# A change to a kernel

A Trainium2 kernel in Tile for eight cores. Each change is traced through the code before it is run; then its result is given, and at the end why.

## The kernel

This version passes the check below. Parts that the changes do not touch are left out, as marked.

~~~python
import contextlib
from concourse import mybir
import concourse.bass as bass
from concourse import masks
ALL = ("core_a", "core_b", "hbm")
F32 = mybir.dt.float32
BF16 = mybir.dt.bfloat16
AF = mybir.ActivationFunctionType
ALU = mybir.AluOpType
ET = mybir.EngineType
NCORE = 8
N = 4096
D = 128
R = N // NCORE
T = R // 128
KT = N // 128
HD = 32
NE = 8
# ... lines 19 to 24 stand in the diff
    return {
        "x": (ALL, None),
        "adj": (ALL, None),
        "L0_gnn_spatial_x": (ALL, None),
    }
def kernel(tc, ins, outs):
    nc = tc.nc
    groups = [list(range(NCORE))]
    out = outs[0][:]
    x_d, adj_d, sp_d = ins["x"][:], ins["adj"][:], ins["L0_gnn_spatial_x"][:]
    st = contextlib.ExitStack()
    with st:
        const = st.enter_context(tc.sbuf_pool(name="const", bufs=1))
        big = st.enter_context(tc.sbuf_pool(name="big", bufs=1))
        work = st.enter_context(tc.sbuf_pool(name="work", bufs=1))
        s0 = tc.sbuf_pool(name="s0", bufs=1)
        s0p = s0.__enter__()
        pid_v = nc.vector.partition_id()
        HC0 = 2048
        A = [[s0p.tile([128, HC0], BF16, name=f"A{t}_{j}") for j in range(2)] for t in range(T)]
        xz = [s0p.tile([128, T, D], BF16, name=f"xz{c}") for c in range(2)]
# ... lines 46 to 49 left out
        for j in range(2):
            nc.sync.dma_start(out=A[0][j][:], in_=adj_d[0:128, j * HC0:(j + 1) * HC0])
        for c, src in enumerate((x_d, sp_d)):
            nc.scalar.dma_start(out=xz[c][:], in_=src.rearrange("(t p) f -> p t f", p=128))
        Wfs = const.tile([128, 2, D], BF16, name="Wfs")
        for c, n in enumerate(("L0_gnn_W_f", "L0_gnn_W_s")):
            nc.scalar.dma_start(out=Wfs[:, c, :], in_=ins[n][:])
        for t in range(1, T):
            for j in range(2):
                nc.sync.dma_start(out=A[t][j][:], in_=adj_d[t * 128:(t + 1) * 128, j * HC0:(j + 1) * HC0])
        rows = const.tile([8, D], BF16, name="rows")
        nc.sync.dma_start(out=rows[0:1, :], in_=ins["L0_gnn_b_f"][:].unsqueeze(0))
        nc.sync.dma_start(out=rows[1:2, :], in_=ins["L0_gnn_b_s"][:].unsqueeze(0))
        nc.sync.dma_start(out=rows[2:5, :], in_=ins["L1_gnn_bqkv"][:].rearrange("(c f) -> c f", c=3))
        nc.sync.dma_start(out=rows[5:6, :], in_=ins["L1_gnn_bout"][:].unsqueeze(0))
        nc.sync.dma_start(out=rows[6:8, :], in_=ins["L0_gnn_W_att"][:].rearrange("(c p) o -> c (p o)", p=128))
        sc = const.tile([128, 2], BF16, name="sc")
        nc.sync.dma_start(out=sc[:, 0:1], in_=ins["L0_gnn_b_att"][:].unsqueeze(0).to_broadcast([128, 1]))
        nc.sync.dma_start(out=sc[:, 1:2], in_=ins["L1_gnn_graph_bias"][:].rearrange("a b c -> a (b c)").to_broadcast([128, 1]))
        Ug = const.tile([128, 3, D], BF16, name="Ug")
        Vg = const.tile([128, 3, D], BF16, name="Vg")
        brow = const.tile([1, 3, D], BF16, name="brow")
        for gi, g in enumerate(("i", "c", "o")):
            nc.sync.dma_start(out=Ug[:, gi, :], in_=ins[f"L0_ffn_U_{g}"][:])
            nc.sync.dma_start(out=Vg[:, gi, :], in_=ins[f"L0_ffn_V_{g}"][:])
            nc.sync.dma_start(out=brow[:, gi, :], in_=ins[f"L0_ffn_b_{g}"][:].unsqueeze(0))
        Wqkv = cload(nc.sync, "Wqkv", [128, 3 * D], ins["L1_gnn_Wqkv"][:])
        Wout = cload(nc.sync, "Wout", [128, D], ins["L1_gnn_Wout"][:])
        W1 = cload(nc.sync, "W1", [128, NE, 256], ins["L1_ffn_W1"][:].rearrange("e d h -> d e h"))
        W2 = cload(nc.sync, "W2", [128, NE, 2, D], ins["L1_ffn_W2"][:].rearrange("e (p c) d -> p e c d", c=2))
        b1r = cload(nc.sync, "b1r", [NE, 256], ins["L1_ffn_b1"][:])
        b2 = cload(nc.sync, "b2", [NE, D], ins["L1_ffn_b2"][:])
        Wg = cload(nc.sync, "Wg", [128, NE], ins["L1_ffn_Wg"][:])
        bgr = const.tile([1, 2, NE], BF16, name="bgr")
        nc.sync.dma_start(out=bgr[:, 0, :], in_=ins["L1_ffn_bg"][:].unsqueeze(0))
        nc.sync.dma_start(out=bgr[:, 1, :], in_=ins["L1_ffn_bias"][:].unsqueeze(0))
        identf = const.tile([128, 128], F32, name="identf")
        masks.make_identity(nc, identf[:])
        ident = const.tile([128, 128], BF16, name="ident")
        nc.vector.tensor_copy(ident[:], identf[:])
        onesb = const.tile([128, 128], BF16, name="onesb")
        nc.vector.memset(onesb[:], 1.0)
        epsd = const.tile([128, 2], F32, name="epsd")
        nc.vector.memset(epsd[:, 0:1], 1e-9)
        nc.vector.memset(epsd[:, 1:2], 1e-5)
        nc.scalar.preload_act_table_set(LNEXP)
        onesf = const.tile([128, 128], F32, name="onesf")
        nc.vector.memset(onesf[:], 1.0)
        avgb = const.tile([128, 128], BF16, name="avgb")
        nc.vector.memset(avgb[:], 1.0 / D)
        cenf = const.tile([128, 128], F32, name="cenf")
        nc.vector.tensor_scalar(cenf[:], identf[:], -1.0 / D, None, op0=ALU.add)
        cenb = const.tile([128, 128], BF16, name="cenb")
        nc.vector.tensor_copy(cenb[:], cenf[:])
        cenh = const.tile([128, 128], BF16, name="cenh")
        nc.vector.tensor_scalar(cenh[:], cenf[:], 0.5, None, op0=ALU.mult)
        AT = big.tile([128, KT, R], BF16, name="AT")
        E = [big.tile([128, 4, R], BF16, name=f"E{g}") for g in range(KT // 4)]
        x1T = big.tile([128, R], F32, name="x1T")
        xTb = big.tile([128, R], BF16, name="xTb")
        halo_in = big.tile([128, 8, W], BF16, name="halo_in")
        xe = big.tile([128, W + R], BF16, name="xe")
        vmask = const.tile([1, 9, W], BF16, name="vmask")
# ... lines 113 to 118 stand in the diff
            for t in range(T):
                nc.vector.bn_stats(st6[:, t, :], xz[0][:, t, :])
                nc.vector.bn_aggr(mv[:, t, :], st6[:, t, :])
            lnv = work.tile([128, T], F32, name="lnv")
            nc.scalar.activation(lnv[:], mv[:, :, 1], AF.Ln, bias=epsd[:, 1:2])
            rs0 = work.tile([128, T], F32, name="rs0")
            nc.scalar.activation(rs0[:], lnv[:], AF.Exp, scale=-0.5)
            xn0 = s0p.tile([128, T, D], BF16, name="xn0")
            for t in range(T):
                nc.vector.tensor_scalar(xn0[:, t, :], xz[0][:, t, :], mv[:, t, 0:1], rs0[:, t:t + 1],
                                        op0=ALU.subtract, op1=ALU.mult)
            zw_ps = []
            for c, src in enumerate((xn0, xz[1])):
                tp = pst.tile([128, 2 * R], BF16, name="tp")
                for t in range(T):
                    nc.tensor.transpose(tp[:, t * 128:(t + 1) * 128], src[:, t, :], ident[:])
                srcT = s0p.tile([128, R], BF16, name=f"srcT{c}")
                nc.scalar.copy(srcT[:], tp[:, 0:R])
                zp = ps.tile([128, T, D], F32, name=f"zw{c}")
# ... lines 138 to 140 left out
            tp = pst.tile([128, 2 * R], BF16, name="tp")
            for t in range(T):
                nc.tensor.transpose(tp[:, t * 128:(t + 1) * 128], xz[0][:, t, :], ident[:])
            nc.scalar.copy(xTb[:], tp[:, 0:R])
            deg_ps = ps.tile([128, T], F32, name="deg_ps")
            for t in range(T):
                for g in range(KT // 8):
                    tp = pst.tile([128, 2 * R], BF16, name="tp")
                    for i in range(8):
                        k = g * 8 + i
                        nc.tensor.transpose(tp[:, i * 128:(i + 1) * 128],
                                            A[t][k // 16][:, (k % 16) * 128:(k % 16 + 1) * 128], ident[:])
                    dst = AT[:, g * 8:(g + 1) * 8, t * 128:(t + 1) * 128]
                    src = tp.rearrange("p (k q) -> p k q", k=8)
                    if g % 2 == 0:
                        nc.vector.tensor_copy(dst, src)
                    else:
                        nc.scalar.copy(dst, src)
# ... lines 159 to 166 stand in the diff
            zall = [s0p.tile([128, NCORE, T, D], BF16, name=f"zall{c}") for c in range(2)]
            for c in range(2):
                nc.vector.tensor_tensor(z[c][:], zw_ps[c][:], dinv[:].unsqueeze(2).to_broadcast([128, T, D]), op=ALU.mult)
            with tc.collective(replica_groups=groups, shared_outs=[zall[0][:], zall[1][:]], sems=2) as cc:
                for c in range(2):
                    inc = cc.remote_dma_broadcast_einops(zall[c].rearrange("p r t f -> p r (t f)"), z[c].rearrange("p t f -> p (t f)"),
                                                         remote_sem=cc.sems[c], repeat="R p f -> S p R f")
                    cc.wait_inc(cc.sems[c], inc, acquire=[zall[c][:]])
            c_ps = ps.tile([128, 8], F32, name="deg_ps")
            rowsf = const.tile([8, D], F32, name="rowsf")
            nc.vector.tensor_copy(rowsf[:], rows[:])
            nc.tensor.transpose(c_ps[:], rowsf[:], identf[0:8, 0:8])
            nc.vector.tensor_copy(cols[:], c_ps[:])
            wattb = const.tile([128, 2, 128], BF16, name="wattb")
            for c in range(2):
                nc.vector.tensor_scalar(wattb[:, c, :], onesf[:], cols[:, 6 + c:7 + c], None, op0=ALU.mult)
            scf = const.tile([128, 2], F32, name="scf")
            nc.vector.tensor_copy(scf[:], sc[:])
            hba = const.tile([128, 1], F32, name="hba")
            nc.vector.tensor_scalar(hba[:], sc[:, 0:1], 0.5, None, op0=ALU.mult)
            Us = const.tile([128, 3, D], BF16, name="Us")
            Vs = const.tile([128, 3, D], BF16, name="Vs")
            bs = const.tile([1, 3, D], BF16, name="bs")
            for gi, su in enumerate((0.5, 1.0, 0.5)):
                nc.vector.tensor_scalar(Us[:, gi, :], Ug[:, gi, :], su, None, op0=ALU.mult)
                nc.vector.tensor_scalar(Vs[:, gi, :], Vg[:, gi, :], su * 0.5, None, op0=ALU.mult)
                nc.vector.tensor_scalar(bs[:, gi, :], brow[:, gi, :], su, None, op0=ALU.mult)
# ... lines 194 to 196 left out
            nc.vector.tensor_copy(vrow[:, 0:W], vmask.rearrange("o r w -> o (r w)")[:, bass.ds(pid_v * W, W)])
            nc.vector.memset(halo[:, 0, :], 0.0)
            b1 = const.tile([128, 2, NE], F32, name="b1")
            b1f = const.tile([NE, 256], F32, name="b1f")
            nc.vector.tensor_copy(b1f[:], b1r[:])
            b1_ps = ps.tile([128, 2, NE], F32, name="deg_ps")
            for c in range(2):
                nc.tensor.transpose(b1_ps[:, c, :], b1f[:, c::2], identf[0:8, 0:8])
            nc.vector.tensor_copy(b1[:], b1_ps[:])
            bgs = const.tile([1, NE], F32, name="bgs")
            nc.vector.tensor_add(bgs[:], bgr[:, 0, :], bgr[:, 1, :])
            Wgf = const.tile([128, NE], F32, name="Wgf")
            nc.vector.tensor_copy(Wgf[:], Wg[:])
            dg = work.tile([128, T, 128], F32, name="dg")
            nc.vector.tensor_tensor(dg[:], identf[:].unsqueeze(1).to_broadcast([128, T, 128]),
                                    dinv[:].unsqueeze(2).to_broadcast([128, T, 128]), op=ALU.mult)
            db_ps = ps.tile([128, R], F32, name="deg_ps")
            nc.tensor.matmul(db_ps[:], onesf[:], dg.rearrange("p t q -> p (t q)"), start=True, stop=True)
            dbc = work.tile([128, R], F32, name="dbc")
            nc.scalar.copy(dbc[:], db_ps[:])
            m_ps = [ps.tile([128, R], F32, name=f"m{c}") for c in range(2)]
            H = [work.tile([128, R], BF16, name=f"H{c}") for c in range(2)]
            with tc.manual_schedule(engines={ET.PE, ET.DVE, ET.Activation}):
                a_ps = ps.tile([128, R], F32, name="zw0")
                xc_ps = ps.tile([128, R], F32, name="zw1")
                nc.scalar.preload_act_table_set(EXPTANH)
                for c in range(2):
                    for k in range(KT):
                        nc.tensor.matmul(m_ps[c][:], zall[c][:, k // T, k % T, :], AT[:, k, :],
                                         start=(k == 0), stop=(k == KT - 1))
                    if c == 0:
                        nc.tensor.matmul(xc_ps[:], cenb[:], xTb[:], start=True, stop=False)
                    if c == 1:
                        nc.tensor.matmul(a_ps[:], wattb[:, 0, :], H[0][:], start=True, stop=False)
                        nc.tensor.matmul(xc_ps[:], cenh[:], H[0][:], start=False, stop=False)
                    m = work.tile([128, R], BF16, name=f"msg{c}")
                    nc.vector.tensor_mul(m[:], m_ps[c][:], dbc[:])
                    nc.vector.tensor_scalar(H[c][:], m[:], cols[:, c:c + 1], 0.0, op0=ALU.add, op1=ALU.max)
                nc.tensor.matmul(a_ps[:], wattb[:, 1, :], H[1][:], start=False, stop=True)
                nc.tensor.matmul(xc_ps[:], cenh[:], H[1][:], start=False, stop=False)
                ta = work.tile([128, R], BF16, name="ta")
                nc.scalar.activation(ta[:], a_ps[:], AF.Tanh, scale=0.5, bias=hba[:])
                nc.scalar.preload_act_table_set(LNEXP)
                df = work.tile([128, R], BF16, name="df")
                nc.vector.tensor_sub(df[:], H[0][:], H[1][:])
                sm = work.tile([128, R], F32, name="sm")
                nc.vector.tensor_add(sm[:], H[0][:], H[1][:])
                t2 = work.tile([128, R], BF16, name="t2")
                nc.vector.tensor_mul(t2[:], df[:], ta[:])
# ... lines 246 to 264 stand in the diff
        late = st.enter_context(tc.sbuf_pool(name="late", bufs=1))
# ... lines 266 to 275 stand in the diff
            nc.vector.tensor_copy(halo[:, 1:, :], halo_in[:])
            nc.vector.tensor_copy(xe[:, 0:W], halo.rearrange("p r w -> p (r w)")[:, bass.ds(pid_v * W, W)])
            xc2 = ps1.tile([128, R], F32, name="xc2")
            def preload(s):
                g_ig = ps.tile([128, 2, B], F32, name="g_ig")
                g_o = ps.tile([128, B], F32, name="g_o")
                sl = slice(s, s + (B - 1) * L + 1, L)
                tgt = (g_ig[:, 0, :], g_ig[:, 1, :], g_o[:])
                for gi in range(3):
                    nc.tensor.matmul(tgt[gi], Us[:, gi, :], xe[:, sl], start=(gi != 1), stop=False, skip_group_check=True)
                for gi in range(3):
                    nc.tensor.matmul(tgt[gi], bs[:, gi, :], vrow[:, sl], start=False, stop=(s == 0), skip_group_check=True)
                return g_ig, g_o, tgt
            nxt = preload(0)
            Hp = HC = None
            for s in range(W + L):
                g_ig, g_o, tgt = nxt
                if s > 0:
                    for gi in range(3):
                        nc.tensor.matmul(tgt[gi], Vs[:, gi, :], Hp, start=False, stop=True, skip_group_check=True)
                if s + 1 < W + L:
                    nxt = preload(s + 1)
                if s == 1:
                    nc.tensor.matmul(xc2[:], cenf[:], x1T[:], start=True, stop=False, skip_group_check=True)
                tg = rec.tile([128, 2, B], F32, name="tg")
                nc.scalar.activation(tg[:], g_ig[:], AF.Tanh)
                to = rec.tile([128, B], F32, name="to")
                nc.scalar.activation(to[:], g_o[:], AF.Tanh)
                C = ps1.tile([128, B], F32, name="C")
                if s > 0:
                    u = rec.tile([128, B], F32, name="u")
                    nc.vector.scalar_tensor_tensor(u[:], tg[:, 0, :], 1.0, tg[:, 1, :], op0=ALU.add, op1=ALU.mult)
                    nc.vector.tensor_add(C[:], u[:], HC[:])
                else:
# ... lines 310 to 321 stand in the diff
                    nc.scalar.activation(ex[:], AT[:, k, :], AF.Exp, scale=scf[:, 1:2])
                    mk = rec.tile([128, R], BF16, name="mk")
                    nc.gpsimd.tensor_scalar(mk[:], AT[:, k, :], 0.0, 0.0, op0=ALU.is_equal, op1=ALU.is_equal)
                    nc.vector.tensor_mul(E[k // 4][:, k % 4, :], ex[:], mk[:])
                if s == W + L - 2:
                    nc.scalar.preload_act_table_set(EXPTANH)
            nc.scalar.preload_act_table_set(LNEXP)
# ... lines 329 to 339 stand in the diff
        attn = big.tile([128, R], BF16, name="attn")
        Wc = const.tile([128, D], BF16, name="Wc")
        cbo = const.tile([128, 1], F32, name="cbo")
# ... lines 343 to 363 stand in the diff
                    s_ps = ps.tile([128, 2, R], F32, name="s_ps")
                    for i in range(2):
                        h = hp * 2 + i
                        nc.tensor.matmul(s_ps[:, i, :], KTt[k // T][h * HD:(h + 1) * HD, (k % T) * 128:(k % T + 1) * 128],
# ... lines 368 to 374 stand in the diff
                for hp in range(2):
                    p = pp.tile([128, 2, R], BF16, name="p")
                    nc.scalar.activation(p[:], cur[hp][:], AF.Exp)
                    pm = pp.tile([128, 2, R], BF16, name="pm")
# ... lines 379 to 385 stand in the diff
                    hs = slice(h * HD, (h + 1) * HD)
                    nc.tensor.matmul(num[hs, :], Vt[k // T][:, k % T, hs], pms[h // 2][:, h % 2, :], start=(k == 0), stop=(k == KT - 1), skip_group_check=True)
# ... lines 388 to 476 stand in the diff
        nc.sync.dma_start(out=out.rearrange("(r t p) f -> p r t f", r=NCORE, p=128), in_=o_all.rearrange("p r (t f) -> p r t f", t=T))
~~~

## The check

Each version is built for the chip and then run in the instruction-level simulator with its race detector on. The run must end, and the outputs must be finite and agree with the reference within bounds. A version can fail by a data race, a semaphore race, a deadlock, NaN or inf, wrong values, a read of memory that it has not written, or a refusal by the build. The simulator fills memory that was never written with NaN and refuses most reads of bytes that still belong to an earlier tile. Tile gives a tile its slot at its first write; tiles of one tag take their slots in the order in which the code first writes them, while other ready work may be reordered; a deadlock over slots is found when the kernel is built. The race detector takes semaphore waits and drains, with what follows from them, as order. Queue order serves between TensorE's matmuls and transposes, except in the row-tile case below; on another engine it does not order a compute instruction's write after an earlier compute instruction's read, whatever the distance. It also counts as data races, when nothing orders them, two engines on one PSUM bank and 32-partition quadrant, reads included; two matmuls from different row tiles of one tiling mode into one bank and quadrant; and two Pool instructions in which different Q7 cores both read or both write the same 16 partitions, the cores being counted from each operand's start partition. A wait on an engine's compute instruction covers its earlier compute instructions. Most reads of SBUF or PSUM bytes last written under another tensor's name are refused, padding included.

## Change 1, to the kernel above

~~~diff
--- before.py
+++ after.py
@@ -19,6 +19,11 @@
 L = 8
 B = R // L
 W = 28
+TOL = 2.0 ** -8
+MW = 520
+I32 = mybir.dt.int32
+BL = 32
+FORCE = False
 LNEXP = "natural_log_exp_and_others"
 EXPTANH = "exp_and_others"
 def input_shard_spec():
@@ -113,6 +118,19 @@
         vrow = const.tile([1, W + R], BF16, name="vrow")
         halo = big.tile([128, 9, W], BF16, name="halo")
         cols = const.tile([128, 8], F32, name="cols")
+        def layer_norm_tail(xc, v_ps, outs_, bias=0.0):
+            sq = work.tile([128, R], BF16, name="sq")
+            nc.scalar.activation(sq[:], xc, AF.Square, bias=bias)
+            nc.tensor.matmul(v_ps, avgb[:], sq[:], start=True, stop=True)
+            lv = work.tile([128, R], F32, name="lv")
+            nc.scalar.activation(lv[:], v_ps, AF.Ln, bias=epsd[:, 1:2])
+            rstd = work.tile([128, R], F32, name="rstd")
+            nc.scalar.activation(rstd[:], lv[:], AF.Exp, scale=-0.5)
+            for o in outs_:
+                if isinstance(bias, float):
+                    nc.vector.tensor_mul(o, xc, rstd[:])
+                else:
+                    nc.vector.scalar_tensor_tensor(o, xc, bias, rstd[:], op0=ALU.add, op1=ALU.mult)
         with tc.psum_pool(name="ps0t", bufs=3) as pst, tc.psum_pool(name="ps0", bufs=1) as ps:
             st6 = work.tile([128, T, 6], F32, name="st6")
             mv = work.tile([128, T, 2], F32, name="mv")
@@ -159,8 +177,10 @@
                 for k in range(KT):
                     nc.tensor.matmul(deg_ps[:, t:t + 1], AT[:, k, t * 128:(t + 1) * 128], onesb[:, 0:1],
                                      start=(k == 0), stop=(k == KT - 1))
+            degs = work.tile([128, T], F32, name="degs")
             lnd = work.tile([128, T], F32, name="lnd")
             nc.scalar.activation(lnd[:], deg_ps[:], AF.Ln, bias=epsd[:, 0:1])
+            nc.vector.tensor_copy(degs[:], deg_ps[:])
             dinv = work.tile([128, T], F32, name="dinv")
             nc.scalar.activation(dinv[:], lnd[:], AF.Exp, scale=-0.5)
             z = [s0p.tile([128, T, D], BF16, name=f"z{c}") for c in range(2)]
@@ -246,19 +266,6 @@
                 nc.tensor.matmul(xc_ps[:], cenh[:], t2[:], start=False, stop=True)
                 nc.vector.tensor_add(sm[:], sm[:], t2[:])
                 nc.vector.scalar_tensor_tensor(x1T[:], sm[:], 0.5, xTb[:], op0=ALU.mult, op1=ALU.add)
-                def layer_norm_tail(xc, v_ps, outs_, bias=0.0):
-                    sq = work.tile([128, R], BF16, name="sq")
-                    nc.scalar.activation(sq[:], xc, AF.Square, bias=bias)
-                    nc.tensor.matmul(v_ps, avgb[:], sq[:], start=True, stop=True)
-                    lv = work.tile([128, R], F32, name="lv")
-                    nc.scalar.activation(lv[:], v_ps, AF.Ln, bias=epsd[:, 1:2])
-                    rstd = work.tile([128, R], F32, name="rstd")
-                    nc.scalar.activation(rstd[:], lv[:], AF.Exp, scale=-0.5)
-                    for o in outs_:
-                        if isinstance(bias, float):
-                            nc.vector.tensor_mul(o, xc, rstd[:])
-                        else:
-                            nc.vector.scalar_tensor_tensor(o, xc, bias, rstd[:], op0=ALU.add, op1=ALU.mult)
                 layer_norm_tail(xc_ps[:], a_ps[:], [xe[:, W:]])
                 nc.scalar.preload_act_table_set(EXPTANH)
         s0.__exit__(None, None, None)
@@ -266,10 +273,19 @@
         with tc.collective(replica_groups=groups, shared_outs=[halo_in[:]], sems=1) as cc:
             inc = cc.remote_dma_broadcast_einops(halo_in[:], xe[:, R:R + W], remote_sem=cc.sems[0], repeat="R p f -> S p R f")
             cc.wait_inc(cc.sems[0], inc, acquire=[halo_in[:]])
+        x1a = late.tile([128, NCORE, R], F32, name="x1a")
+        with tc.collective(replica_groups=groups, shared_outs=[x1a[:]], sems=1) as cc:
+            inc = cc.remote_dma_broadcast_einops(x1a[:], x1T[:], remote_sem=cc.sems[0], repeat="R p f -> S p R f")
+            cc.wait_inc(cc.sems[0], inc, acquire=[x1a[:]])
         Hall = big.tile([128, B, L], BF16, name="Hall")
+        Hst = big.tile([128, B], BF16, name="Hst")
+        Cst = big.tile([128, 2, B], F32, name="Cst")
+        okc = big.tile([128, 8], F32, name="okc")
         x2T = big.tile([128, R], F32, name="x2T")
-        xn2 = big.tile([128, R], BF16, name="xn2")
-        xn2a = late.tile([128, NCORE, R], BF16, name="xn2a")
+        xn2m = big.tile([128, MW], BF16, name="xn2m")
+        xn2 = xn2m[:, 0:R]
+        xn2am = late.tile([128, NCORE, MW], BF16, name="xn2am")
+        xn2a = xn2am[:, :, 0:R]
         with tc.psum_pool(name="ps_rec", bufs=2) as ps, tc.psum_pool(name="ps_rec1", bufs=1) as ps1, \
                 tc.sbuf_pool(name="rec", bufs=3) as rec, \
                 tc.manual_schedule(engines={ET.PE, ET.DVE, ET.Activation}):
@@ -310,12 +326,14 @@
                     nc.vector.scalar_tensor_tensor(C[:], tg[:, 0, :], 1.0, tg[:, 1, :], op0=ALU.add, op1=ALU.mult)
                 tcn = ps1.tile([128, B], F32, name="tcn")
                 nc.scalar.activation(tcn[:], C[:], AF.Tanh, scale=0.5)
-                Hn = Hall[:, :, s - W] if s >= W else rec.tile([128, B], BF16, name="Hn")[:]
+                Hn = Hall[:, :, s - W] if s >= W else Hst[:] if s == W - 1 else rec.tile([128, B], BF16, name="Hn")[:]
                 nc.vector.scalar_tensor_tensor(Hn, to[:], 1.0, tcn[:], op0=ALU.add, op1=ALU.mult)
                 if s < W + L - 1:
                     HC = rec.tile([128, B], F32, name="HC")
                     nc.vector.scalar_tensor_tensor(HC[:], Hn, 0.5, C[:], op0=ALU.mult, op1=ALU.mult)
                 Hp = Hn
+                if s == W - 1 or s == W + L - 1:
+                    nc.vector.tensor_copy(Cst[:, (s - W + 1) // L, :], C[:])
                 k = s - 2
                 if 0 <= k < KT:
                     ex = rec.tile([128, R], BF16, name="ex")
@@ -329,11 +347,23 @@
             Hf = Hall.rearrange("p b l -> p (b l)")
             nc.tensor.matmul(xc2[:], cenh[:], Hf, start=False, stop=True, skip_group_check=True)
             v2 = ps1.tile([128, R], F32, name="v2")
-            layer_norm_tail(xc2[:], v2[:], [xn2[:]])
+            layer_norm_tail(xc2[:], v2[:], [xn2])
+            dd = work.tile([128, 2, B], F32, name="dd")
+            nc.vector.tensor_sub(dd[:, 0, 1:], Hst[:, 1:], Hall[:, 0:B - 1, L - 1])
+            nc.vector.tensor_sub(dd[:, 1, 1:], Cst[:, 0, 1:], Cst[:, 1, 0:B - 1])
+            nc.vector.tensor_mul(dd[:, :, 1:], dd[:, :, 1:], dd[:, :, 1:])
+            nc.vector.tensor_scalar(dd[:, :, 1:], dd[:, :, 1:], TOL * TOL, None, op0=ALU.is_le)
+            msg = xn2m[:, R:MW]
+            nc.vector.tensor_copy(msg[:, 0:1], Hst[:, 0:1])
+            nc.vector.tensor_copy(msg[:, 1:2], Hall[:, B - 1, L - 1:L])
+            msgf = msg[:, 2:8].bitcast(F32)
+            nc.vector.tensor_copy(msgf[:, 0:1], Cst[:, 0, 0:1])
+            nc.vector.tensor_copy(msgf[:, 1:2], Cst[:, 1, B - 1:B])
+            nc.vector.tensor_reduce(msgf[:, 2:3], dd[:, :, 1:], axis=mybir.AxisListType.XY, op=ALU.add)
             nc.vector.scalar_tensor_tensor(x2T[:], Hf, 0.5, x1T[:], op0=ALU.mult, op1=ALU.add)
-        with tc.collective(replica_groups=groups, shared_outs=[xn2a[:]], sems=1) as cc:
-            inc = cc.remote_dma_broadcast_einops(xn2a[:], xn2[:], remote_sem=cc.sems[0], repeat="R p f -> S p R f")
-            cc.wait_inc(cc.sems[0], inc, acquire=[xn2a[:]])
+        with tc.collective(replica_groups=groups, shared_outs=[xn2am[:]], sems=1) as cc:
+            inc = cc.remote_dma_broadcast_einops(xn2am[:], xn2m[:], remote_sem=cc.sems[0], repeat="R p f -> S p R f")
+            cc.wait_inc(cc.sems[0], inc, acquire=[xn2am[:]])
         QT = big.tile([128, R], BF16, name="QT")
         KTt = [late.tile([128, R], BF16, name=f"KTt{r}") for r in range(NCORE)]
         Vt = [late.tile([128, T, D], BF16, name=f"Vt{r}") for r in range(NCORE)]
@@ -343,21 +373,188 @@
         x3T = big.tile([128, R], F32, name="x3T")
         xn3 = big.tile([128, R], BF16, name="xn3")
         xn3f = big.tile([128, R], F32, name="xn3f")
+        o_all = late.tile([128, NCORE, T * D], BF16, name="o_all")
+        okr = big.tile([1, 4], F32, name="okr")
+        o_own = big.tile([128, T, D], BF16, name="o_own")
+        acc = big.tile([128, T, D], F32, name="acc")
+        def post_attention(ps):
+            fin = ps.tile([128, 2, R], F32, name="s_ps")
+            xc3 = ps.tile([128, 2, R], F32, name="s_ps")
+            nc.tensor.matmul(xc3[:, 0, :], cenf[:], x2T[:], start=True, stop=False)
+            nc.tensor.matmul(fin[:, 1, 0:1], cenf[:], cols[:, 5:6], start=True, stop=True)
+            nc.vector.tensor_copy(cbo[:], fin[:, 1, 0:1])
+            nc.tensor.matmul(xc3[:, 0, :], Wc[:], attn[:], start=False, stop=True)
+            nc.tensor.matmul(fin[:, 0, :], Wout[:], attn[:], start=True, stop=True)
+            layer_norm_tail(xc3[:, 0, :], xc3[:, 1, :], [xn3[:], xn3f[:]], bias=cbo[:])
+            nc.vector.scalar_tensor_tensor(x3T[:], fin[:, 0, :], cols[:, 5:6], x2T[:], op0=ALU.add, op1=ALU.add)
+        def moe():
+            with tc.psum_pool(name="ps_g", bufs=1) as psg, tc.psum_pool(name="ps_h", bufs=4) as psh, tc.psum_pool(name="ps_y", bufs=2) as psy, \
+                    tc.sbuf_pool(name="moe", bufs=4) as mo:
+                hs_ = {}
+                def first(e):
+                    for c in range(2):
+                        h_ps = psh.tile([128, R], F32, name="h_ps")
+                        nc.tensor.matmul(h_ps[:], W1[:, e, c::2], xn3[:], start=True, stop=True)
+                        hh = mo.tile([128, R], BF16, name=f"hh{c}")
+                        nc.scalar.activation(hh[:], h_ps[:], AF.Relu, bias=b1[:, c, e:e + 1])
+                        hs_[e, c] = hh
+                first(0)
+                lg_ps = psg.tile([128, T, NE], F32, name="g_ps")
+                for t in range(T):
+                    nc.tensor.matmul(lg_ps[:, t, :], xn3f[:, t * 128:(t + 1) * 128], Wgf[:], start=True, stop=False)
+                    nc.tensor.matmul(lg_ps[:, t, :], onesf[0:1, :], bgs[:], start=False, stop=True)
+                lg = work.tile([128, T, NE], F32, name="lg")
+                nc.vector.tensor_copy(lg[:], lg_ps[:])
+                top = work.tile([128, T, 8], F32, name="top")
+                for t in range(T):
+                    nc.vector.max(top[:, t, :], lg[:, t, :])
+                dm = work.tile([128, T], F32, name="dm")
+                nc.vector.tensor_sub(dm[:], top[:, :, 1], top[:, :, 0])
+                ed = work.tile([128, T], F32, name="ed")
+                nc.scalar.activation(ed[:], dm[:], AF.Exp)
+                w1 = work.tile([128, T], F32, name="w1")
+                nc.vector.tensor_scalar(w1[:], ed[:], 1.0, None, op0=ALU.add)
+                nc.vector.reciprocal(w1[:], w1[:])
+                w2 = work.tile([128, T], F32, name="w2")
+                nc.vector.tensor_mul(w2[:], ed[:], w1[:])
+                nc.vector.tensor_sub(w1[:], w1[:], w2[:])
+                c1 = work.tile([128, T, NE], F32, name="c1")
+                c2 = work.tile([128, T, NE], F32, name="c2")
+                bcs = [128, T, NE]
+                nc.vector.tensor_tensor(c1[:], lg[:], top[:, :, 0:1].to_broadcast(bcs), op=ALU.is_ge)
+                nc.vector.tensor_tensor(c2[:], lg[:], top[:, :, 1:2].to_broadcast(bcs), op=ALU.is_ge)
+                nc.vector.tensor_mul(c1[:], c1[:], w1[:].unsqueeze(2).to_broadcast(bcs))
+                nc.vector.tensor_mul(c2[:], c2[:], w2[:].unsqueeze(2).to_broadcast(bcs))
+                cb = work.tile([128, T, NE], F32, name="cb")
+                nc.vector.tensor_add(cb[:], c1[:], c2[:])
+                ct_ps = psg.tile([NE, R], F32, name="g_ps")
+                for t in range(T):
+                    nc.tensor.transpose(ct_ps[:, t * 128:(t + 1) * 128], cb[:, t, :], identf[:])
+                combT = big.tile([NE, R], BF16, name="combT")
+                nc.vector.tensor_copy(combT[:], ct_ps[:])
+                a_ps = psg.tile([128, T, D], F32, name="g2_ps")
+                for t in range(T):
+                    nc.tensor.matmul(a_ps[:, t, :], x3T[:, t * 128:(t + 1) * 128], identf[:], start=True, stop=False)
+                    nc.tensor.matmul(a_ps[:, t, :], combT[:, t * 128:(t + 1) * 128], b2[:], start=False, stop=True)
+                nc.vector.tensor_copy(acc[:], a_ps[:])
+                for e in range(NE):
+                    if e + 1 < NE:
+                        first(e + 1)
+                    y_ps = psy.tile([128, T, D], F32, name="y_ps")
+                    for t in range(T):
+                        for c in range(2):
+                            nc.tensor.matmul(y_ps[:, t, :], hs_[e, c][:, t * 128:(t + 1) * 128], W2[:, e, c, :], start=(c == 0), stop=(c == 1))
+                    for t in range(T):
+                        dst = o_own if e == NE - 1 else acc
+                        nc.vector.scalar_tensor_tensor(dst[:, t, :], y_ps[:, t, :], cb[:, t, e:e + 1], acc[:, t, :], op0=ALU.mult, op1=ALU.add)
+        def kv(r, ps):
+            kv_ps = ps.tile([128, 2, R], F32, name="s_ps")
+            nc.tensor.matmul(kv_ps[:, 0, :], Wqkv[:, D:2 * D], xn2a[:, r, :], start=True, stop=True)
+            for t in range(T):
+                nc.tensor.matmul(kv_ps[:, 1, t * 128:(t + 1) * 128], xn2a[:, r, t * 128:(t + 1) * 128],
+                                 Wqkv[:, 2 * D:3 * D], start=True, stop=True)
+            nc.vector.tensor_scalar(KTt[r][:], kv_ps[:, 0, :], cols[:, 3:4], None, op0=ALU.add)
+            nc.vector.tensor_copy(Vt[r].rearrange("p t d -> p (t d)"), kv_ps[:, 1, :])
+        def fallback():
+            hA = o_all.rearrange("p r f -> p (r f)")
+            scr = AT.rearrange("p k q -> p (k q)")
+            S = scr[:, 0:2 * N].bitcast(F32)
+            P = scr[:, 2 * N:3 * N]
+            Ar = scr[:, 3 * N:4 * N]
+            PT = [E[g].rearrange("p a b -> p (a b)").rearrange("p (k q) -> p k q", q=128) for g in range(2)]
+            with tc.psum_pool(name="fb_ps", bufs=1) as ps, tc.sbuf_pool(name="fb", bufs=1) as fb:
+                Hc = fb.tile([128, 1], BF16, name="Hc")
+                Cc = fb.tile([128, 1], F32, name="Cc")
+                xb = fb.tile([128, BL], BF16, name="xb")
+                hb = fb.tile([128, BL], BF16, name="hb")
+                G = fb.tile([128, 3, BL], F32, name="G")
+                tg = fb.tile([128, 3], F32, name="fb_tg")
+                uu = fb.tile([128, 2], F32, name="fb_u")
+                mk = fb.tile([128, R], F32, name="fb_mk")
+                mx = fb.tile([128, 2], F32, name="fb_mx")
+                Qr = fb.tile([128, 128], BF16, name="Qr")
+                av = fb.tile([128, 128], BF16, name="av")
+                xc = ps.tile([128, R], F32, name="fb_xc")
+                v = ps.tile([128, R], F32, name="fb_v")
+                for r in range(NCORE):
+                    nc.tensor.matmul(xc[:], cenf[:], x1a[:, r, :], start=True, stop=True)
+                    layer_norm_tail(xc[:], v[:], [xn2am[:, r, 0:R]])
+                nc.vector.memset(Hc[:], 0.0)
+                nc.vector.memset(Cc[:], 0.0)
+                for r in range(NCORE):
+                    with tc.For_i(0, R, BL) as i:
+                        nc.vector.tensor_copy(xb[:], xn2am[:, r, 0:R][:, bass.ds(i, BL)])
+                        g_ps = v[:, 0:3 * BL].rearrange("p (g f) -> p g f", g=3)
+                        for gi in range(3):
+                            nc.tensor.matmul(g_ps[:, gi, :], Us[:, gi, :], xb[:], start=True, stop=False)
+                            nc.tensor.matmul(g_ps[:, gi, :], bs[:, gi, :], onesb[0:1, 0:BL], start=False, stop=True)
+                        nc.vector.tensor_copy(G[:], g_ps)
+                        for j in range(BL):
+                            for gi in range(3):
+                                nc.tensor.matmul(xc[:, gi:gi + 1], Vs[:, gi, :], Hc[:], start=True, stop=True)
+                            nc.vector.tensor_add(tg[:], xc[:, 0:3], G[:, :, j])
+                            nc.scalar.activation(tg[:], tg[:], AF.Tanh)
+                            nc.vector.scalar_tensor_tensor(uu[:, 0:1], tg[:, 0:1], 1.0, tg[:, 1:2], op0=ALU.add, op1=ALU.mult)
+                            nc.vector.scalar_tensor_tensor(uu[:, 1:2], Hc[:], 0.5, Cc[:], op0=ALU.mult, op1=ALU.mult)
+                            nc.vector.tensor_add(Cc[:], uu[:, 0:1], uu[:, 1:2])
+                            nc.scalar.activation(uu[:, 0:1], Cc[:], AF.Tanh, scale=0.5)
+                            nc.vector.scalar_tensor_tensor(Hc[:], tg[:, 2:3], 1.0, uu[:, 0:1], op0=ALU.add, op1=ALU.mult)
+                            nc.vector.tensor_copy(hb[:, j:j + 1], Hc[:])
+                        nc.vector.tensor_copy(hA[:, r * R:(r + 1) * R][:, bass.ds(i, BL)], hb[:])
+                for r in range(NCORE):
+                    nc.vector.scalar_tensor_tensor(x1a[:, r, :], hA[:, r * R:(r + 1) * R], 0.5, x1a[:, r, :], op0=ALU.mult, op1=ALU.add)
+                    nc.tensor.matmul(xc[:], cenf[:], x1a[:, r, :], start=True, stop=True)
+                    layer_norm_tail(xc[:], v[:], [xn2am[:, r, 0:R]])
+                nc.vector.tensor_copy(x2T[:], x1a[:, bass.ds(pid_v, 1), :].rearrange("p o f -> p (o f)"))
+                nc.vector.tensor_copy(xn2m[:], xn2am[:, bass.ds(pid_v, 1), :].rearrange("p o f -> p (o f)"))
+                nc.tensor.matmul(xc[:], Wqkv[:, 0:D], xn2, start=True, stop=True)
+                nc.vector.tensor_scalar(QT[:], xc[:], cols[:, 2:3], HD ** -0.5, op0=ALU.add, op1=ALU.mult)
+            with tc.psum_pool(name="fb_kv", bufs=1) as ps:
+                for r in range(NCORE):
+                    kv(r, ps)
+            with tc.psum_pool(name="fb_ps2", bufs=1) as ps, tc.sbuf_pool(name="fb2", bufs=1) as fb:
+                mk = fb.tile([128, R], F32, name="fb_mk")
+                mx = fb.tile([128, 2], F32, name="fb_mx")
+                xc = ps.tile([128, R], F32, name="fb_xc")
+                o_ps = ps.tile([128, 128], F32, name="fb_o")
+                tp = ps.tile([128, 2 * R], BF16, name="fb_tp")
+                for t in range(T):
+                    qs = slice(t * 128, (t + 1) * 128)
+                    nc.sync.dma_start(out=Ar, in_=adj_d[qs, :])
+                    for h in range(4):
+                        hs = slice(h * HD, (h + 1) * HD)
+                        for r in range(NCORE):
+                            ks = slice(r * R, (r + 1) * R)
+                            nc.tensor.matmul(xc[:], QT[hs, qs], KTt[r][hs, :], start=True, stop=True)
+                            nc.vector.scalar_tensor_tensor(S[:, ks], Ar[:, ks], scf[:, 1:2], xc[:], op0=ALU.mult, op1=ALU.add)
+                            nc.vector.tensor_scalar(mk[:], Ar[:, ks], 0.0, None, op0=ALU.not_equal)
+                            nc.vector.tensor_mul(S[:, ks], S[:, ks], mk[:])
+                            nc.vector.tensor_scalar(mk[:], mk[:], 1e9, -1e9, op0=ALU.mult, op1=ALU.add)
+                            nc.vector.tensor_add(S[:, ks], S[:, ks], mk[:])
+                        nc.vector.tensor_reduce(mx[:, 0:1], S, axis=mybir.AxisListType.X, op=ALU.max)
+                        nc.vector.tensor_scalar(S, S, mx[:, 0:1], None, op0=ALU.subtract)
+                        nc.scalar.activation(S, S, AF.Exp)
+                        nc.vector.tensor_reduce(mx[:, 1:2], S, axis=mybir.AxisListType.X, op=ALU.add)
+                        nc.vector.reciprocal(mx[:, 1:2], mx[:, 1:2])
+                        nc.vector.tensor_scalar(P, S, mx[:, 1:2], None, op0=ALU.mult)
+                        for g in range(KT // 8):
+                            for i in range(8):
+                                k = g * 8 + i
+                                nc.tensor.transpose(tp[:, i * 128:(i + 1) * 128], P[:, k * 128:(k + 1) * 128], ident[:])
+                            nc.vector.tensor_copy(PT[g // 2][:, (g % 2) * 8:(g % 2 + 1) * 8, :], tp.rearrange("p (k q) -> p k q", k=8))
+                        for k in range(KT):
+                            nc.tensor.matmul(o_ps[hs, :], Vt[k // T][:, k % T, hs], PT[k // 16][:, k % 16, :], start=(k == 0), stop=(k == KT - 1), skip_group_check=True)
+                        nc.vector.tensor_scalar(attn[hs, qs], o_ps[hs, :], cols[hs, 4:5], None, op0=ALU.add)
+            with tc.psum_pool(name="fb_ps3", bufs=2) as ps:
+                post_attention(ps)
+            moe()
         with tc.psum_pool(name="ps_acc", bufs=1) as psa, tc.psum_pool(name="ps_s", bufs=3) as ps, tc.sbuf_pool(name="pp", bufs=4) as pp, \
                 tc.manual_schedule(engines={ET.PE, ET.DVE, ET.Activation}):
             num = psa.tile([128, R], F32, name="num")
             den = psa.tile([128, R], F32, name="den")
             q_ps = ps.tile([128, 2, R], F32, name="s_ps")
-            nc.tensor.matmul(q_ps[:, 0, :], Wqkv[:, 0:D], xn2[:], start=True, stop=True)
+            nc.tensor.matmul(q_ps[:, 0, :], Wqkv[:, 0:D], xn2, start=True, stop=True)
             nc.vector.tensor_scalar(QT[:], q_ps[:, 0, :], cols[:, 2:3], HD ** -0.5, op0=ALU.add, op1=ALU.mult)
-            def kv(r):
-                kv_ps = ps.tile([128, 2, R], F32, name="s_ps")
-                nc.tensor.matmul(kv_ps[:, 0, :], Wqkv[:, D:2 * D], xn2a[:, r, :], start=True, stop=True)
-                for t in range(T):
-                    nc.tensor.matmul(kv_ps[:, 1, t * 128:(t + 1) * 128], xn2a[:, r, t * 128:(t + 1) * 128],
-                                     Wqkv[:, 2 * D:3 * D], start=True, stop=True)
-                nc.vector.tensor_scalar(KTt[r][:], kv_ps[:, 0, :], cols[:, 3:4], None, op0=ALU.add)
-                nc.vector.tensor_copy(Vt[r].rearrange("p t d -> p (t d)"), kv_ps[:, 1, :])
             def scores(k):
                 res = []
                 for hp in range(2):
@@ -368,7 +565,7 @@
                                          QT[h * HD:(h + 1) * HD, :], start=True, stop=True)
                     res.append(s_ps)
                 return res
-            kv(0)
+            kv(0, ps)
             cur = scores(0)
             for k in range(KT):
                 pms = []
@@ -379,7 +576,7 @@
                     nc.vector.tensor_tensor(pm[:], p[:], E[k // 4][:, k % 4, :].unsqueeze(1).to_broadcast([128, 2, R]), op=ALU.mult)
                     pms.append(pm)
                 if k % T == 1 and k // T + 1 < NCORE:
-                    kv(k // T + 1)
+                    kv(k // T + 1, ps)
                 if k + 1 < KT:
                     cur = scores(k + 1)
                 for h in range(4):
@@ -388,89 +585,56 @@
                 for h in range(4):
                     hs = slice(h * HD, (h + 1) * HD)
                     nc.tensor.matmul(den[hs, :], onesb[:, 0:HD], pms[h // 2][:, h % 2, :], start=(k == 0), stop=(k == KT - 1), skip_group_check=True)
+                if k == 6:
+                    bnd = xn2am[:, :, R:MW]
+                    bndf = work.tile([128, NCORE, 3], F32, name="bndf")
+                    nc.vector.tensor_copy(bndf[:], bnd[:, :, 2:8].bitcast(F32))
+                    db = work.tile([128, 2, NCORE - 1], F32, name="db")
+                    nc.vector.tensor_sub(db[:, 0, :], bnd[:, 1:, 0], bnd[:, 0:NCORE - 1, 1])
+                    nc.vector.tensor_sub(db[:, 1, :], bndf[:, 1:, 0], bndf[:, 0:NCORE - 1, 1])
+                    nc.vector.tensor_mul(db[:], db[:], db[:])
+                    nc.vector.tensor_scalar(db[:], db[:], TOL * TOL, None, op0=ALU.is_le)
+                    nc.vector.tensor_reduce(okc[:, 0:1], db[:], axis=mybir.AxisListType.XY, op=ALU.add)
+                    nc.vector.tensor_reduce(okc[:, 1:2], bndf[:, :, 2], axis=mybir.AxisListType.X, op=ALU.add)
+                    gd = work.tile([128, T], F32, name="gd")
+                    nc.vector.tensor_scalar(gd[:], degs[:], scf[:, 1:2], None, op0=ALU.mult)
+                    nc.vector.tensor_mul(gd[:], gd[:], gd[:])
+                    nc.vector.tensor_scalar(gd[:], gd[:], 900.0, None, op0=ALU.is_le)
+                    nc.vector.tensor_reduce(okc[:, 2:3], gd[:], axis=mybir.AxisListType.X, op=ALU.add)
                 if k == 4:
                     wsum = work.tile([128, 1], F32, name="wsum")
                     nc.vector.tensor_reduce(wsum[:], Wout[:], axis=mybir.AxisListType.X, op=ALU.add)
                     nc.vector.tensor_scalar(wsum[:], wsum[:], 1.0 / D, None, op0=ALU.mult)
                     nc.vector.tensor_scalar(Wc[:], Wout[:], wsum[:], None, op0=ALU.subtract)
-            lden = work.tile([128, R], F32, name="lv")
+            lden = work.tile([128, R], F32, name="lden")
             nc.scalar.activation(lden[:], den[:], AF.Ln)
             rden = work.tile([128, R], F32, name="rstd")
             nc.scalar.activation(rden[:], lden[:], AF.Exp, scale=-1.0)
             an = work.tile([128, R], BF16, name="sq")
             nc.vector.tensor_mul(an[:], num[:], rden[:])
             nc.vector.tensor_scalar(attn[:], an[:], cols[:, 4:5], None, op0=ALU.add)
-            fin = ps.tile([128, 2, R], F32, name="s_ps")
-            xc3 = ps.tile([128, 2, R], F32, name="s_ps")
-            nc.tensor.matmul(xc3[:, 0, :], cenf[:], x2T[:], start=True, stop=False)
-            nc.tensor.matmul(fin[:, 1, 0:1], cenf[:], cols[:, 5:6], start=True, stop=True)
-            nc.vector.tensor_copy(cbo[:], fin[:, 1, 0:1])
-            nc.tensor.matmul(xc3[:, 0, :], Wc[:], attn[:], start=False, stop=True)
-            nc.tensor.matmul(fin[:, 0, :], Wout[:], attn[:], start=True, stop=True)
-            layer_norm_tail(xc3[:, 0, :], xc3[:, 1, :], [xn3[:], xn3f[:]], bias=cbo[:])
-            nc.vector.scalar_tensor_tensor(x3T[:], fin[:, 0, :], cols[:, 5:6], x2T[:], op0=ALU.add, op1=ALU.add)
-        o_all = late.tile([128, NCORE, T * D], BF16, name="o_all")
-        o_own = big.tile([128, T, D], BF16, name="o_own")
-        acc = big.tile([128, T, D], F32, name="acc")
-        with tc.psum_pool(name="ps_g", bufs=1) as psg, tc.psum_pool(name="ps_h", bufs=4) as psh, tc.psum_pool(name="ps_y", bufs=2) as psy, \
-                tc.sbuf_pool(name="moe", bufs=4) as mo:
-            hs_ = {}
-            def first(e):
-                for c in range(2):
-                    h_ps = psh.tile([128, R], F32, name="h_ps")
-                    nc.tensor.matmul(h_ps[:], W1[:, e, c::2], xn3[:], start=True, stop=True)
-                    hh = mo.tile([128, R], BF16, name=f"hh{c}")
-                    nc.scalar.activation(hh[:], h_ps[:], AF.Relu, bias=b1[:, c, e:e + 1])
-                    hs_[e, c] = hh
-            first(0)
-            lg_ps = psg.tile([128, T, NE], F32, name="g_ps")
-            for t in range(T):
-                nc.tensor.matmul(lg_ps[:, t, :], xn3f[:, t * 128:(t + 1) * 128], Wgf[:], start=True, stop=False)
-                nc.tensor.matmul(lg_ps[:, t, :], onesf[0:1, :], bgs[:], start=False, stop=True)
-            lg = work.tile([128, T, NE], F32, name="lg")
-            nc.vector.tensor_copy(lg[:], lg_ps[:])
-            top = work.tile([128, T, 8], F32, name="top")
-            for t in range(T):
-                nc.vector.max(top[:, t, :], lg[:, t, :])
-            dm = work.tile([128, T], F32, name="dm")
-            nc.vector.tensor_sub(dm[:], top[:, :, 1], top[:, :, 0])
-            ed = work.tile([128, T], F32, name="ed")
-            nc.scalar.activation(ed[:], dm[:], AF.Exp)
-            w1 = work.tile([128, T], F32, name="w1")
-            nc.vector.tensor_scalar(w1[:], ed[:], 1.0, None, op0=ALU.add)
-            nc.vector.reciprocal(w1[:], w1[:])
-            w2 = work.tile([128, T], F32, name="w2")
-            nc.vector.tensor_mul(w2[:], ed[:], w1[:])
-            nc.vector.tensor_sub(w1[:], w1[:], w2[:])
-            c1 = work.tile([128, T, NE], F32, name="c1")
-            c2 = work.tile([128, T, NE], F32, name="c2")
-            bcs = [128, T, NE]
-            nc.vector.tensor_tensor(c1[:], lg[:], top[:, :, 0:1].to_broadcast(bcs), op=ALU.is_ge)
-            nc.vector.tensor_tensor(c2[:], lg[:], top[:, :, 1:2].to_broadcast(bcs), op=ALU.is_ge)
-            nc.vector.tensor_mul(c1[:], c1[:], w1[:].unsqueeze(2).to_broadcast(bcs))
-            nc.vector.tensor_mul(c2[:], c2[:], w2[:].unsqueeze(2).to_broadcast(bcs))
-            cb = work.tile([128, T, NE], F32, name="cb")
-            nc.vector.tensor_add(cb[:], c1[:], c2[:])
-            ct_ps = psg.tile([NE, R], F32, name="g_ps")
-            for t in range(T):
-                nc.tensor.transpose(ct_ps[:, t * 128:(t + 1) * 128], cb[:, t, :], identf[:])
-            combT = big.tile([NE, R], BF16, name="combT")
-            nc.vector.tensor_copy(combT[:], ct_ps[:])
-            a_ps = psg.tile([128, T, D], F32, name="g2_ps")
-            for t in range(T):
-                nc.tensor.matmul(a_ps[:, t, :], x3T[:, t * 128:(t + 1) * 128], identf[:], start=True, stop=False)
-                nc.tensor.matmul(a_ps[:, t, :], combT[:, t * 128:(t + 1) * 128], b2[:], start=False, stop=True)
-            nc.vector.tensor_copy(acc[:], a_ps[:])
-            for e in range(NE):
-                if e + 1 < NE:
-                    first(e + 1)
-                y_ps = psy.tile([128, T, D], F32, name="y_ps")
-                for t in range(T):
-                    for c in range(2):
-                        nc.tensor.matmul(y_ps[:, t, :], hs_[e, c][:, t * 128:(t + 1) * 128], W2[:, e, c, :], start=(c == 0), stop=(c == 1))
-                for t in range(T):
-                    dst = o_own if e == NE - 1 else acc
-                    nc.vector.scalar_tensor_tensor(dst[:, t, :], y_ps[:, t, :], cb[:, t, e:e + 1], acc[:, t, :], op0=ALU.mult, op1=ALU.add)
+            post_attention(ps)
+            okd = work.tile([128, R], F32, name="okd")
+            nc.gpsimd.tensor_scalar(okd[:], lden[:], -34.5, None, op0=ALU.is_ge)
+            okh = work.tile([128, R], F32, name="okh")
+            nc.gpsimd.tensor_scalar(okh[:], lden[:], 69.0, None, op0=ALU.is_le)
+            nc.gpsimd.tensor_tensor(okd[:], okd[:], okh[:], op=ALU.mult)
+        moe()
+        with tc.psum_pool(name="ps_f", bufs=1) as ps:
+            f_ps = ps.tile([1, R], F32, name="f_ps")
+            nc.tensor.matmul(f_ps[:], onesf[:, 0:1], okd[:], start=True, stop=True)
+            nc.vector.tensor_reduce(okr[:, 3:4], f_ps[:], axis=mybir.AxisListType.X, op=ALU.add)
+            f2_ps = ps.tile([1, 4], F32, name="f2_ps")
+            nc.tensor.matmul(f2_ps[:, 0:3], onesf[:, 0:1], okc[:, 0:3], start=True, stop=True)
+            nc.vector.tensor_copy(okr[:, 0:3], f2_ps[:, 0:3])
+            okt = work.tile([1, 1], F32, name="okt")
+            nc.vector.tensor_reduce(okt[:], okr[:], axis=mybir.AxisListType.X, op=ALU.add)
+            want = 128.0 * (2 * (NCORE - 1) + NCORE * 2 * (B - 1) + T) + 128.0 * R
+            badi = work.tile([1, 1], I32, name="badi")
+            nc.vector.tensor_scalar(badi[:], okt[:], want, None, op0=ALU.is_equal if FORCE else ALU.not_equal)
+        bad = nc.values_load(badi[:], min_val=0, max_val=1)
+        with tc.If(bad > 0):
+            fallback()
         with tc.collective(replica_groups=groups, shared_outs=[o_all[:]], sems=1) as cc:
             inc = cc.remote_dma_broadcast_einops(o_all[:], o_own.rearrange("p t f -> p (t f)"), remote_sem=cc.sems[0], repeat="R p f -> S p R f")
             cc.wait_inc(cc.sems[0], inc, acquire=[o_all[:]])
~~~

### Trace

**Step 1. Hunks in order.**
- Constants `TOL`, `MW`=520, `I32`, `BL`=32, `FORCE`=False are added.
- `layer_norm_tail` moves up to before the first PSUM pool. It uses work tags `sq`, `lv`, `rstd` and const `avgb`, `epsd`.
- `degs` [128,4] F32 copies `deg_ps`.
- A new collective gathers `x1T` into `x1a` [128,8,512] F32 in `late`.
- `Hst`, `Cst`, `okc` are added. `xn2` becomes a view of `xn2m` [128,520], and `xn2a` a view of `xn2am`.
- The recurrence saves state at s=27 and s=35.
- `dd` and an 8-column message tail are added, and the gather now carries 520 columns.
- `post_attention` and `moe` become functions, `kv` moves out of the attention block and takes `ps`, and `fallback` is new.
- Boundary, degree and `lden` checks feed `badi`, which is loaded for `tc.If(bad > 0)`. `o_all` is created earlier.

**Step 2. Moved function.** Do its names exist at each call? `avgb` and `epsd` are filled before the definition, and `work` is open throughout. The first call is still `layer_norm_tail(xc_ps[:], a_ps[:], [xe[:, W:]])`. The body is unchanged, so this closes.

**Step 3. `degs`.** Activation reads `deg_ps` for `lnd` and VectorE reads the same bank. The Trainium skill counts two engines reading one bank and quadrant as a collision, but these are accesses to one tile by two engines, which Tile serializes per bank. The tag `deg_ps` is next taken by `c_ps`, whose first write waits for the release, which now covers both readers.

**Step 4. State capture.** L=8, B=64, W=28, so s runs 0..35.
- s=0: `Hn` is a `rec` tile, no copy.
- s=27: `Hn = Hst[:]`, all 64 columns, and `Cst[:, (27-28+1)//8=0]` is written.
- s=28: `Hp` is `Hst`, a [128,64] bf16 operand, and `Hn = Hall[:, :, 0]`.
- s=35: `Hall[:, :, 7]` and `Cst[:, 8//8=1]`.

`C` is a one-buffer PSUM tile; its next first write waits for the copy, which is already in VectorE's order. No later wait leads back to it, so no cycle forms. At s=35 `HC` is not made and not needed.

**Step 5. `dd` and the tail.** Is any unwritten byte read? `dd[:, 0, 1:]` and `dd[:, 1, 1:]` are written; every later use is `dd[:, :, 1:]`. Column 0 stays unread. The tail `xn2m[:, 512:520]` takes columns 0 and 1 as bf16, and columns 2:8 as three F32. Byte offset 514*2=1028 is a multiple of 4, so the bitcast meets the operand alignment rule. `msgf` 0, 1 and 2 are all written, so all 1040 bytes are defined before the broadcast. The reduction writes F32, so no low-precision accumulation arises.

**Step 6. Received tail.** `bnd[:, :, 2:8].bitcast(F32)` has row step 520 bf16 = 260 F32 and offset 257 F32, giving [128,8,3], the shape of `bndf`. `db` is [128,2,7], with sources `bnd[:, 1:, 0]` and `bnd[:, 0:7, 1]`, seven each. Core 0's own start is left out, which is right as it has no predecessor. These VectorE operations run at k=6, after `cc.wait_inc(... acquire=[xn2am[:]])`.

**Step 7. The count.** Per partition: `okc[0]` can reach 14, `okc[1]` 8*2*63=1008, `okc[2]` 4; the sum 1026*128=131328. `okd` gives 128*512=65536. The total is 196864, and `want` is 128*(14+1008+4)+65536, the same number. It is below 2^24, so VectorE's F32 sum is exact. `okr` columns 0:3 and 3:4 are both written before `okr[:]` is reduced; `okc[:, 0:3]` alone is read.

Could a check legitimately miss? A state difference above 2^-8, or a degree times bias above 30, selects `fallback`. The inputs are not printed, so the fallback needs to be right as well.

**Step 8. Pool operations.** `nc.gpsimd.tensor_scalar(okd[:], lden[:], ...)` reads SBUF, not `den` in PSUM, so it is legal. All three instructions start at partition 0, so each core stays on its own partitions. `lden` now has its own tag; `layer_norm_tail` inside `post_attention` takes `lv` without disturbing it.

**Step 9. Space.** Padded to 32 bytes, the visible tiles give const 22464, big 86752, work 26432, late 16384+8320+3*8192=49280: 184928. With `pp` (16384) it is 201312, against about 208 KiB. The margin is over 11 KiB. `moe` and the `fb` pools are smaller than `pp`. PSUM: attention 2+6 banks, `moe` 2+4+2, `fb_ps` 2, `fb_kv` 2, `fb_ps2` 3, `fb_ps3` 4, `ps_f` 2. All fit in eight.

**Step 10. Refactored bodies.** `post_attention` in the attention block writes `xc3` and then `fin` with three slots of `s_ps`; earlier score tiles are consumed by then. In `fb_ps3` two slots hold the two tiles. `moe()` called twice asks for a second `combT` with bufs=1; the first one's last reader is a matmul of the first call, so it can be released.

**Step 11. Fallback recurrence.** First, LN of `x1a` goes into `xn2am[:, r, 0:R]`. `Hc`, `Cc` are zeroed. For_i takes i=0, 32, ..., 480, 16 trips for each r. `xb` is 32 columns, and `g_ps` is 96 columns of `v`; each gate's start and stop are consecutive, so a later `start` clears only bits of finished groups. At j=0 `xc[:, 0:3]` plus `G[:, :, 0]` gives gates; j=31 fills `hb[:, 31:32]`. `uu` computes u + 0.5*H*C, the main path's formula. `hA` is `o_all` storage, fully written for each r before being read. `fb`'s `mk`, `mx`, `Qr`, `av` are never written, so they take no slot.

**Step 12. Fallback attention.** `S` occupies AT elements 0:8192, `P` 8192:12288, `Ar` 12288:16384: disjoint, inside one tensor's 16384. `PT` is E0 and E1, [128,16,128] each. For h=0..3 the row tile changes, but each `xc` matmul follows VectorE's read of the preceding one, which itself waited for that matmul; row tiles cannot overlap. `o_ps[hs, :]` are separate quadrants. Masking gives S*mk + (mk-1)*1e9, correct for softmax.

**Step 13. Collectives and the branch.** `fallback` holds no collective, so cores may branch differently. Could a peer write `o_all` while it is scratch? `shared_outs=[o_all[:]]` follows the If in the code, and a collective's ready signals are what peers wait for; the local accesses to `o_all` come before it. The internals of the collective are not printed. `x1a` is acquired before its only readers. `badi` is 0 or 1, within `min_val=0, max_val=1`.

**Step 14. Weighing.** No fault was found. The riskiest new access is `o_all` as scratch inside the conditional, closed by the later `tc.collective(... shared_outs=[o_all[:]])`. The residual risk is builder treatment of tiles first written inside `If` and `For_i`. The forecast is that the version will pass.

Verdict before the run: it passes the check (chance of passing: 77 in 100).

### Result

The version produced NaN or inf.

~~~text
concourse.bass_interp.WorkerFailure: Worker process crashed during simulation: 2 (exit code 1), 3 (exit code 1), 5 (exit code 1)
Worker 2 raised bass_rust.NonfiniteError: xn2m_744 has 1 nan elements, 0.0015024038461538462%
(The other workers' errors are in this exception's `raised`, and on stderr.)
~~~

## Trying a fix

Worker 2's message counts one NaN in `xn2m_744`: 0.0015024 percent is 1 in 128*520 = 66560, the whole bf16 tile. Outside `fallback`, only the broadcast of `xn2m[:]` reads it whole. The change writes F32 `Cst` values through `msgf = msg[:, 2:8].bitcast(F32)`, but sends them as bf16. A finite F32's low half is arbitrary mantissa bits; its bf16 exponent is all ones about once in 256 values. With 256 such halves per core, about one NaN or inf is expected. Workers 3 and 5 also crashed; their errors are not printed. The tail must be finite bf16 at every read, the whole-row copy in `fallback` included. High and residual bf16 parts supply that and preserve the 2^-8 comparison, which one rounded value would not; the count, at most 126, is exact.

~~~diff
--- before.py
+++ after.py
@@ -357,8 +357,10 @@
             nc.vector.tensor_copy(msg[:, 0:1], Hst[:, 0:1])
             nc.vector.tensor_copy(msg[:, 1:2], Hall[:, B - 1, L - 1:L])
-            msgf = msg[:, 2:8].bitcast(F32)
-            nc.vector.tensor_copy(msgf[:, 0:1], Cst[:, 0, 0:1])
-            nc.vector.tensor_copy(msgf[:, 1:2], Cst[:, 1, B - 1:B])
-            nc.vector.tensor_reduce(msgf[:, 2:3], dd[:, :, 1:], axis=mybir.AxisListType.XY, op=ALU.add)
+            nc.vector.tensor_copy(msg[:, 2:3], Cst[:, 0, 0:1])
+            nc.vector.tensor_copy(msg[:, 3:4], Cst[:, 1, B - 1:B])
+            nc.vector.tensor_sub(msg[:, 4:5], Cst[:, 0, 0:1], msg[:, 2:3])
+            nc.vector.tensor_sub(msg[:, 5:6], Cst[:, 1, B - 1:B], msg[:, 3:4])
+            nc.vector.tensor_reduce(okc[:, 3:4], dd[:, :, 1:], axis=mybir.AxisListType.XY, op=ALU.add)
+            nc.vector.tensor_copy(msg[:, 6:8], okc[:, 3:4].to_broadcast([128, 2]))
             nc.vector.scalar_tensor_tensor(x2T[:], Hf, 0.5, x1T[:], op0=ALU.mult, op1=ALU.add)
         with tc.collective(replica_groups=groups, shared_outs=[xn2am[:]], sems=1) as cc:
@@ -589,5 +591,6 @@
                     bnd = xn2am[:, :, R:MW]
                     bndf = work.tile([128, NCORE, 3], F32, name="bndf")
-                    nc.vector.tensor_copy(bndf[:], bnd[:, :, 2:8].bitcast(F32))
+                    nc.vector.tensor_add(bndf[:, :, 0:2], bnd[:, :, 2:4], bnd[:, :, 4:6])
+                    nc.vector.tensor_copy(bndf[:, :, 2], bnd[:, :, 6])
                     db = work.tile([128, 2, NCORE - 1], F32, name="db")
                     nc.vector.tensor_sub(db[:, 0, :], bnd[:, 1:, 0], bnd[:, 0:NCORE - 1, 1])
~~~

All eight tail columns are now written as finite bf16 numbers, so the broadcast and the fallback's row copy meet no reinterpreted half-words. High plus residual restores C to about 2^-17 relative, and the total 196864 is unchanged. `okc[:, 3:4]` was spare, so no space is added. The remaining risk lies past the first failure: the branch, the scratch views and the late checks have not yet run. Chance of passing: 72 in 100.

The patched version passed the check.

The pass bears out that the reinterpreted words caused the NaN; the patched version was not run on a chip. It cures the fault by removing the patterns and adds no order beyond the new data dependences. It gives up exact F32 boundary states for two bf16 parts. Viewing both broadcast operands as F32 is another place to mend, untested; the whole-row bf16 copy in `fallback` would still meet the patterns. The pass does not show that `fallback` was taken, and neither hunk was tested alone.

## Why change 1 failed

The deciding rule is that every element is finite in the dtype under which an access such as this broadcast reads it; it comes from the check, which fails NaN or inf, and from the message. Before the change `xn2` held only VectorE's bf16 results, and no F32 word lay in it.

On a chip only the checker objects: the broadcast copies bf16 bytes to a bf16 buffer, and the bitcast recovers the same F32 words (not run).

The trace in hindsight. Step 5 stopped short. It named the bitcast, checked that offset 1028 is a multiple of 4, and concluded "so all 1040 bytes are defined before the broadcast", which is true. It asked only whether the bytes were written, and never whether each bf16 element was finite, which is what it missed. The printed lines hold the answer: the tile's dtype, the operand of the collective and the check's list of failures. Splitting one F32 word into two halves would have shown it.

Of the bitcast on the receiving side, step 6 tested only stride, offset and shape. That bitcast restores whole words and was not itself at fault, but it was a second chance to ask what lay in the buffer between. Step 14 then found no fault, ranked `o_all` as the riskiest access and forecast a pass, which was false.

The recount in step 7 holds: 131328 + 65536 = 196864 equals `want`. The passing run of the patched version showed no second fault, but it does not establish the fallback reasoning in steps 11 and 12, since it does not show that the branch was taken.

To carry over. When a change packs F32 words into a BF16 tile through `bitcast`, read each half as a bf16 value: a finite word's low half can be a NaN pattern, which a checker that tests an access in the dtype of that access will report.
